# A change to a kernel

A Trainium2 kernel in raw Bass. Each change is traced through the code before it is run; then its result is given, and at the end why.

## The kernel

This version passes the check below.

~~~python
from contextlib import ExitStack
import concourse.bass as bass
from concourse import mybir
F32 = mybir.dt.float32
BF16 = mybir.dt.bfloat16
FP16 = mybir.dt.float16
I32 = mybir.dt.int32
ALU = mybir.AluOpType
ACT = mybir.ActivationFunctionType
AX = mybir.AxisListType
P = 128
PARTS = 3
BANK = 512
CHUNK_E = 8
QUARTERS = 4
ROWS = 125
SELECTED = 14
AHEAD = 10
MADE_AHEAD = 2
HIGH_AT, LOW_AT = 1, 2
LAYER1_AT, LAYER2_AT, LAYER3_AT = 2, 4, 6
def field_order(vocab):
    by_size = sorted(range(len(vocab)), key=lambda f: (vocab[f], f))
    return by_size[:SELECTED] + sorted(by_size[SELECTED:])
def at_least(engine, sem, value):
    if not (isinstance(value, int) and value <= 0):
        engine.wait_ge(sem, value)
def dlrm_tower(nc, ids, ids_by_field, tables, w_inner, dense, w1z, w1d, b1, w2, b2, w3, out):
    B, F = ids.shape
    E = tables[0].shape[1]
    U = w_inner.shape[1]
    KD = dense.shape[0]
    H1 = w1z.shape[1]
    H2 = w2.shape[1]
    M1, M2 = H1 // P, H2 // P
    TILES = B // P
    PAIRS = TILES // 2
    PB = 2 * P
    K = PARTS * F
    CHUNKS = E // CHUNK_E
    CCOLS = CHUNK_E * P
    CQ = CHUNKS // QUARTERS
    EQ = E // QUARTERS
    NS = SELECTED
    NG = F - NS
    GROUPS = NS // 2
    blocks = [tables[j].shape[0] // ROWS for j in range(NS)]
    C = blocks[0]
    assert U == P and K <= P and B % PB == 0 and M1 * PB == 2 * BANK and M2 * PB == BANK
    assert all(tables[j].shape[0] % ROWS == 0 and tables[j].shape[0] <= 2048 for j in range(NS))
    assert all(c == C for c in blocks) and GROUPS == CHUNKS - 1
    with ExitStack() as ctx:
        def sb(name, shape, dt):
            return ctx.enter_context(nc.sbuf_tensor(name, shape, dt))
        def sem(name):
            return ctx.enter_context(nc.semaphore(name))
        def sems(name, n=2):
            return [sem(f"{name}{k}") for k in range(n)]
        scratch = nc.dram_tensor("ids_fp16", [TILES, NS, P], FP16, kind="Internal").ap()
        idx = sb("idx", [P, 2, F], I32)
        emb = sb("emb", [P, 2, NG, E], F32)
        split = sb("split", [P, 2, E, P], BF16)
        moved = sb("moved", [P, 2, E, P], BF16)
        squares = sb("squares", [U, 2, EQ + 1, P], F32)
        table_parts = sb("table_parts", [ROWS, NS, C, PARTS, E], BF16)
        ids_all = sb("ids_all", [P, 2, NS, P], FP16)
        row_int = sb("row_int", [ROWS, C], I32)
        row_of = sb("row_of", [ROWS, C, P], FP16)
        onehot = sb("onehot", [ROWS, 4, 2, C, P], BF16)
        z = sb("z", [U, PB], F32)
        w_rep = sb("w_rep", [K, U], F32)
        w_parts = sb("w_parts", [K, PARTS, U], BF16)
        w1z_sb = sb("w1z_sb", [U, H1], F32)
        w1d_sb = sb("w1d_sb", [KD, H1], F32)
        w2_sb = sb("w2_sb", [P, M1, H2], F32)
        w3_sb = sb("w3_sb", [P, M2], F32)
        b1_sb = sb("b1_sb", [P, M1], F32)
        b2_sb = sb("b2_sb", [P, M2], F32)
        dense_sb = sb("dense_sb", [KD, B], F32)
        h1 = sb("h1", [P, M1, PB], F32)
        h2 = sb("h2", [P, M2, PB], F32)
        y_sb = sb("y_sb", [1, B], F32)
        stage = moved[0:ROWS, :, :, :].rearrange("p k e b -> p (k e b)").bitcast(F32)[:, 0:NS * C * E].rearrange(
            "p (j c e) -> p j c e", j=NS, c=C)
        ids_int = split[0:NS, 0, :, :].rearrange("p e b -> p (e b)").bitcast(I32)[:, 0:B]
        ids_half = split[0:NS, 1, :, :].rearrange("p e b -> p (e b)").bitcast(FP16)[:, 0:B]
        delta = ctx.enter_context(nc.psum_tensor("delta", [P, 2, CCOLS], F32))
        chosen = ctx.enter_context(nc.psum_tensor("chosen", [P, 2, BANK], F32))
        hid = ctx.enter_context(nc.psum_tensor("hid", [P, 2 * BANK], F32))
        hid2 = hid[:, 0:BANK]
        yps = hid[:, BANK:2 * BANK]
        ids_ready = sems("ids_ready")
        ids_int_ready = sem("ids_int_ready")
        ids_half_ready = sem("ids_half_ready")
        ids_scratched = sem("ids_scratched")
        ids_all_ready = sems("ids_all_ready")
        gathered = sems("gathered")
        transposed = sems("transposed")
        rows_counted = sem("rows_counted")
        row_of_ready = sem("row_of_ready")
        table_loaded = sems("table_loaded", GROUPS)
        table_high = sem("table_high")
        table_rest = sem("table_rest")
        table_mid = sem("table_mid")
        table_low = sem("table_low")
        onehot_ready = sem("onehot_ready")
        chosen_ready = sem("chosen_ready")
        chosen_placed = sem("chosen_placed")
        pad_zero = sem("pad_zero")
        w_loaded = sem("w_loaded")
        mlp_loaded = sem("mlp_loaded")
        w_step = sem("w_step")
        high_ready = sem("high_ready")
        rest_ready = sem("rest_ready")
        mid_ready = sem("mid_ready")
        low_ready = sem("low_ready")
        delta_ready = sem("delta_ready")
        squared = sem("squared")
        reduced = sem("reduced")
        hid1_ready = sem("hid1_ready")
        h1_ready = sem("h1_ready")
        hid2_ready = sem("hid2_ready")
        h2_ready = sem("h2_ready")
        y_ready = sem("y_ready")
        y_free = sem("y_free")
        stored = sem("stored")
        gather_gate = sem("gather_gate")
        sync_gate = sem("sync_gate")
        MLP_LOADS = 7
        MAIN = ROWS - ROWS % 16
        block = ctx.enter_context(nc.Block())
        def tile_after(q, k, n):
            return q + (k + n) // 2, (k + n) % 2
        def turn_ahead(q, k, c, n, last):
            d, g = (c + n) // CHUNKS, (c + n) % CHUNKS
            if g == GROUPS or (last and k + d > 1):
                return None
            return (*tile_after(q, k, d), g)
        @block.sync
        def _(sp):
            def load_ids(q, k):
                sp.dma_start(idx[:, k, :], ids[bass.ds(q * PB + k * P, P), :]).then_inc(ids_ready[k], 16)
            def load_ids_all(q, k):
                src = scratch[bass.ds(q * 2 + k, 1), :, :].rearrange("t j b -> (t j b)")
                sp.dma_start(ids_all[:, k, :, :].rearrange("p j b -> p (j b)"),
                             src.partition_broadcast(P)).then_inc(ids_all_ready[k], 16)
            def transpose_tile(q, k):
                sp.wait_ge(low_ready, 2 * q + k + 1)
                sp.sem_inc(sync_gate, 1)
                sp.wait_ge(chosen_placed, (2 * q + k + 1) * GROUPS)
                sp.sem_inc(sync_gate, 1)
                at_least(sp, delta_ready, (2 * q + k - 1) * CHUNKS)
                sp.sem_inc(sync_gate, 1)
                sp.dma_start_transpose(moved[:, k, :, :], split[:, k, :, :].rearrange("b e r -> b (e r)")
                                       ).then_inc(transposed[k], 16)
            def refill(q, k):
                sp.wait_ge(gathered[k], (q + 1) * (16 * NG))
                sp.sem_inc(sync_gate, 1)
                sp.wait_ge(onehot_ready, (2 * q + k + 1) * GROUPS)
                sp.sem_inc(sync_gate, 1)
                load_ids(q + 1, k)
                load_ids_all(q + 1, k)
            def step(q):
                for k in range(2):
                    transpose_tile(q, k)
                    refill(q, k)
            load_ids(0, 0)
            sp.dma_start(ids_int, ids_by_field[0:NS, :]).then_inc(ids_int_ready, 16)
            sp.wait_ge(ids_half_ready, 1)
            sp.dma_start(scratch.rearrange("t j b -> j t b"), ids_half.rearrange("j (t b) -> j t b", b=P)
                         ).then_inc(ids_scratched, 16)
            sp.wait_ge(ids_scratched, 16)
            for k in range(2):
                load_ids_all(0, k)
            load_ids(0, 1)
            for n in range(PARTS):
                sp.dma_start(w_rep[n * F:(n + 1) * F, :], w_inner).then_inc(w_loaded, 16)
            for dst, src in ((w1z_sb[:], w1z), (w1d_sb[:], w1d), (w2_sb[:], w2.rearrange("(k p) n -> p k n", p=P)),
                             (w3_sb[:], w3), (b1_sb[:], b1), (b2_sb[:], b2), (dense_sb[:], dense)):
                sp.dma_start(dst, src).then_inc(mlp_loaded, 16)
            sp.wait_ge(pad_zero, 1)
            step(0)
            with sp.Fori(1, PAIRS - 1) as q:
                step(q)
            for k in range(2):
                transpose_tile(PAIRS - 1, k)
            sp.wait_ge(y_free, PAIRS + 1)
            sp.dma_start(out.rearrange("b n -> n b"), y_sb[:]).then_inc(stored, 16)
            sp.wait_ge(stored, 16)
        @block.gpsimd
        def _(pool):
            def gather_pair(q):
                for k in range(2):
                    pool.wait_ge(ids_ready[k], q * 16 + 16)
                    at_least(pool, low_ready, 2 * q + k - 1)
                    pool.sem_inc(gather_gate, 1)
                    for f in range(NG):
                        nc.gpsimd.indirect_dma_start(
                            emb[:, k, f, :], None, tables[NS + f][:],
                            bass.IndirectOffsetOnAxis(ap=idx[:, k, NS + f:NS + f + 1], axis=0)
                        ).then_inc(gathered[k], 16)
            nc.gpsimd.iota(row_int[:], [[1, C]], base=0, channel_multiplier=C).then_inc(rows_counted, 1)
            gather_pair(0)
            with pool.Fori(1, PAIRS) as q:
                gather_pair(q)
        def gathered_part(k, part):
            at = part * F + NS
            return split[:, k, :, at:at + NG].rearrange("b e f -> b f e")
        @block.scalar
        def _(act):
            def split_high(q, k):
                act.wait_ge(gathered[k], q * (16 * NG) + 16 * NG)
                at_least(act, transposed[k], q * 16)
                nc.scalar.copy(gathered_part(k, 0), emb[:, k, :, :]).then_inc(high_ready, 1)
            def split_mid(q, k):
                act.wait_ge(rest_ready, 2 * q + k + 1)
                nc.scalar.copy(gathered_part(k, 1), emb[:, k, :, :]).then_inc(mid_ready, 1)
            def place_chosen(q, k, g):
                act.wait_ge(chosen_ready, (2 * q + k) * GROUPS + g + 1)
                if g == 0:
                    at_least(act, transposed[k], q * 16)
                dst = split[:, k, :, 0:K].rearrange("b e (n f) -> b f n e", n=PARTS)
                nc.scalar.copy(dst[:, 2 * g:2 * g + 2, :, :],
                               chosen[:, (k + g) % 2, 0:2 * PARTS * E].rearrange("b (j n e) -> b j n e", j=2, n=PARTS)
                               ).then_inc(chosen_placed, 1)
            def square(q, k, c):
                n = (2 * q + k) * CHUNKS + c
                act.wait_ge(delta_ready, n + 1)
                slot = c // CQ % 2
                if c % CQ == 0:
                    at_least(act, reduced, (2 * q + k) * QUARTERS + c // CQ - 1)
                e0 = c % CQ * CHUNK_E
                nc.scalar.activation(squares[:, slot, e0:e0 + CHUNK_E, :].rearrange("u e b -> u (e b)"),
                                     delta[:, c % 2, :], ACT.Square).then_inc(squared, 1)
            def relu1(q):
                act.wait_ge(hid1_ready, q + 1)
                for m in range(M1):
                    nc.scalar.activation(h1[:, m, :], hid[:, m * PB:(m + 1) * PB], ACT.Relu,
                                         bias=b1_sb[:, m:m + 1]).then_inc(h1_ready, 1)
            def relu2(q):
                act.wait_ge(hid2_ready, q + 1)
                for m in range(M2):
                    nc.scalar.activation(h2[:, m, :], hid2[:, m * PB:(m + 1) * PB], ACT.Relu,
                                         bias=b2_sb[:, m:m + 1]).then_inc(h2_ready, 1)
            def copy_y(q):
                act.wait_ge(y_ready, q + 1)
                nc.scalar.copy(y_sb[:, bass.ds(q * PB, PB)], yps[0:1, 0:PB]).then_inc(y_free, 1)
            mlp = {LAYER1_AT: relu1, LAYER2_AT: relu2, LAYER3_AT: copy_y}
            def step(q, first=False, last=False):
                for k in range(2):
                    ahead = not (last and k == 1)
                    for c in range(CHUNKS):
                        if turn := turn_ahead(q, k, c, AHEAD, last):
                            place_chosen(*turn)
                        if not first and k == 0 and c in mlp:
                            mlp[c](q - 1)
                        square(q, k, c)
                        if ahead and c == HIGH_AT:
                            split_high(*tile_after(q, k, 1))
                        if ahead and c == LOW_AT:
                            split_mid(*tile_after(q, k, 1))
            for j in range(NS):
                for rows in (slice(0, MAIN), slice(MAIN, ROWS)):
                    act.dma_start(stage[rows, j, :, :], tables[j].rearrange("(p c) e -> p c e", p=ROWS)[rows, :, :]
                                  ).then_inc(table_loaded[j // 2], 16)
            for g in range(GROUPS + 2):
                if g < GROUPS:
                    act.wait_ge(table_loaded[g], 4 * 16)
                    for j in (2 * g, 2 * g + 1):
                        last = nc.scalar.copy(table_parts[:, j, :, 0, :], stage[:, j, :, :])
                    last.then_inc(table_high, 1)
                if 0 < g <= GROUPS:
                    act.wait_ge(table_rest, g)
                    for j in (2 * g - 2, 2 * g - 1):
                        last = nc.scalar.copy(table_parts[:, j, :, 1, :], stage[:, j, :, :])
                    last.then_inc(table_mid, 1)
                if g == 2:
                    act.wait_ge(pad_zero, 1)
                if g >= 2:
                    place_chosen(0, 0, g - 2)
            split_high(0, 0)
            split_mid(0, 0)
            for n in range(CHUNKS, AHEAD):
                place_chosen(0, 1, n - CHUNKS)
            act.wait_ge(mlp_loaded, 16 * MLP_LOADS)
            act.sem_inc(y_free, 1)
            step(0, first=True)
            with act.Fori(1, PAIRS - 1) as q:
                step(q)
            step(PAIRS - 1, last=True)
            relu1(PAIRS - 1)
            relu2(PAIRS - 1)
            copy_y(PAIRS - 1)
        @block.vector
        def _(dve):
            def split_rest(q, k):
                dve.wait_ge(high_ready, 2 * q + k + 1)
                nc.vector.tensor_tensor(emb[:, k, :, :], emb[:, k, :, :], gathered_part(k, 0),
                                        ALU.subtract).then_inc(rest_ready, 1)
            def split_low(q, k):
                dve.wait_ge(mid_ready, 2 * q + k + 1)
                nc.vector.tensor_tensor(gathered_part(k, 2), emb[:, k, :, :], gathered_part(k, 1),
                                        ALU.subtract).then_inc(low_ready, 1)
            def make_onehot(q, k, g):
                n = (2 * q + k) * GROUPS + g
                if g == 0:
                    dve.wait_ge(ids_all_ready[k], q * 16 + 16)
                at_least(dve, chosen_ready, n - 2)
                for j in (2 * g, 2 * g + 1):
                    last = nc.vector.tensor_tensor(
                        onehot[:, g % 4, j % 2, :, :],
                        ids_all[0:ROWS, k, j, :].unsqueeze(1).to_broadcast([ROWS, C, P]), row_of[:], ALU.is_equal)
                last.then_inc(onehot_ready, 1)
            def reduce_quarter(q, k, r, first=False):
                n = (2 * q + k) * QUARTERS + r
                dve.wait_ge(squared, (2 * q + k) * CHUNKS + (r + 1) * CQ)
                at_least(dve, reduced, n)
                if r == QUARTERS - 1:
                    if not first and k == 0:
                        dve.wait_ge(hid1_ready, q)
                    dst = z[:, k * P:(k + 1) * P]
                else:
                    dst = squares[:, (r + 1) % 2, EQ, :]
                nc.vector.tensor_reduce(dst, squares[:, r % 2, 0:EQ + (r > 0), :].rearrange("u e b -> u b e"),
                                        AX.X, ALU.add).then_inc(reduced, 1)
            def step(q, first=False, last=False):
                for k in range(2):
                    ahead = not (last and k == 1)
                    for c in range(CHUNKS):
                        if turn := turn_ahead(q, k, c, AHEAD + MADE_AHEAD, last):
                            make_onehot(*turn)
                        if ahead and c == HIGH_AT:
                            split_rest(*tile_after(q, k, 1))
                        if ahead and c == LOW_AT:
                            split_low(*tile_after(q, k, 1))
                        if c % CQ == CQ - 1:
                            reduce_quarter(q, k, c // CQ, first)
            dve.wait_ge(ids_int_ready, 16)
            nc.vector.tensor_copy(ids_half, ids_int).then_inc(ids_half_ready, 1)
            dve.wait_ge(rows_counted, 1)
            nc.vector.tensor_copy(row_of[:], row_int[:].unsqueeze(2).to_broadcast([ROWS, C, P])
                                  ).then_inc(row_of_ready, 1)
            dve.wait_ge(row_of_ready, 1)
            dve.wait_ge(ids_scratched, 16)
            nc.vector.memset(split[:, :, :, K:P], 0.0).then_inc(pad_zero, 1)
            for g in range(GROUPS + 1):
                if g < GROUPS:
                    dve.wait_ge(table_high, g + 1)
                    for j in (2 * g, 2 * g + 1):
                        last = nc.vector.tensor_tensor(stage[:, j, :, :], stage[:, j, :, :],
                                                       table_parts[:, j, :, 0, :], ALU.subtract)
                    last.then_inc(table_rest, 1)
                if g > 0:
                    dve.wait_ge(table_mid, g)
                    for j in (2 * g - 2, 2 * g - 1):
                        last = nc.vector.tensor_tensor(table_parts[:, j, :, 2, :], stage[:, j, :, :],
                                                       table_parts[:, j, :, 1, :], ALU.subtract)
                    last.then_inc(table_low, 1)
                    make_onehot(0, 0, g - 1)
            dve.wait_ge(w_loaded, 16 * PARTS)
            done = 0
            for n in range(PARTS):
                nc.vector.tensor_copy(w_parts[:, n, :], w_rep[:]).then_inc(w_step, 1)
                done += 1
                if n < PARTS - 1:
                    dve.wait_ge(w_step, done)
                    nc.vector.tensor_tensor(w_rep[:], w_rep[:], w_parts[:, n, :], ALU.subtract).then_inc(w_step, 1)
                    done += 1
                    dve.wait_ge(w_step, done)
            split_rest(0, 0)
            split_low(0, 0)
            for n in range(CHUNKS, AHEAD + MADE_AHEAD):
                make_onehot(0, 1, n - CHUNKS)
            step(0, first=True)
            with dve.Fori(1, PAIRS - 1) as q:
                step(q)
            step(PAIRS - 1, last=True)
        @block.tensor
        def _(pe):
            def choose(q, k, g):
                n = (2 * q + k) * GROUPS + g
                pe.wait_ge(onehot_ready, n + 1)
                at_least(pe, chosen_placed, n - 1)
                for j in (2 * g, 2 * g + 1):
                    at = j % 2 * PARTS * E
                    for c in range(C):
                        last = nc.tensor.matmul(chosen[:, (k + g) % 2, at:at + PARTS * E], onehot[:, g % 4, j % 2, c, :],
                                                table_parts[:, j, c, :, :].rearrange("p n e -> p (n e)"),
                                                start=(c == 0), stop=(c == C - 1))
                last.then_inc(chosen_ready, 1)
            def product(q, k, c):
                n = (2 * q + k) * CHUNKS + c
                at_least(pe, squared, n - 1)
                for part in range(PARTS):
                    for h in range(CCOLS // BANK):
                        e0 = c * CHUNK_E + h * (BANK // P)
                        last = nc.tensor.matmul(delta[:, c % 2, h * BANK:(h + 1) * BANK], w_parts[:, part, :],
                                                moved[0:K, k, e0:e0 + BANK // P, :].rearrange("r e b -> r (e b)"),
                                                start=(part == 0), stop=(part == PARTS - 1))
                last.then_inc(delta_ready, 1)
            def layer1(q):
                pe.wait_ge(reduced, (q + 1) * (2 * QUARTERS))
                pe.wait_ge(y_free, q + 1)
                for m in range(M1):
                    o = hid[:, m * PB:(m + 1) * PB]
                    nc.tensor.matmul(o, w1z_sb[:, m * P:(m + 1) * P], z[:], start=True, stop=False)
                    last = nc.tensor.matmul(o, w1d_sb[:, m * P:(m + 1) * P], dense_sb[:, bass.ds(q * PB, PB)],
                                            start=False, stop=True)
                last.then_inc(hid1_ready, 1)
            def layer2(q):
                pe.wait_ge(h1_ready, q * M1 + M1)
                for m in range(M2):
                    for j in range(M1):
                        last = nc.tensor.matmul(hid2[:, m * PB:(m + 1) * PB], w2_sb[:, j, m * P:(m + 1) * P],
                                                h1[:, j, :], start=(j == 0), stop=(j == M1 - 1))
                last.then_inc(hid2_ready, 1)
            def layer3(q):
                pe.wait_ge(h2_ready, q * M2 + M2)
                for j in range(M2):
                    last = nc.tensor.matmul(yps[0:1, 0:PB], w3_sb[:, j:j + 1], h2[:, j, :],
                                            start=(j == 0), stop=(j == M2 - 1))
                last.then_inc(y_ready, 1)
            mlp = {LAYER1_AT: layer1, LAYER2_AT: layer2, LAYER3_AT: layer3}
            def step(q, first=False, last=False):
                for k in range(2):
                    for c in range(CHUNKS):
                        if turn := turn_ahead(q, k, c, AHEAD, last):
                            choose(*turn)
                        if not first and k == 0 and c in mlp:
                            mlp[c](q - 1)
                        if c == 0:
                            pe.wait_ge(transposed[k], q * 16 + 16)
                        product(q, k, c)
            for g in range(GROUPS):
                pe.wait_ge(table_low, g + 1)
                choose(0, 0, g)
            for n in range(CHUNKS, AHEAD):
                choose(0, 1, n - CHUNKS)
            pe.wait_ge(w_step, 2 * PARTS - 1)
            pe.wait_ge(mlp_loaded, 16 * MLP_LOADS)
            step(0, first=True)
            with pe.Fori(1, PAIRS - 1) as q:
                step(q)
            step(PAIRS - 1, last=True)
            layer1(PAIRS - 1)
            layer2(PAIRS - 1)
            layer3(PAIRS - 1)
def kernel(**inputs):
    import numpy as np
    import concourse.bacc as bacc
    from concourse.bass_utils import run_bass_kernel_spmd
    nc = bacc.Bacc("TRN2", target_bir_lowering=False, num_devices=1)
    arrays = {}
    def dram(name, a):
        arrays[name] = np.ascontiguousarray(a)
        return nc.dram_tensor(name, a.shape, mybir.dt.from_np(a.dtype), kind="ExternalInput").ap()
    fields = inputs["ids"].shape[1]
    order = field_order([inputs[f"tbl_{f}"].shape[0] for f in range(fields)])
    z_units = inputs["L0_rec_inner_w"].shape[0]
    ids = dram("ids", inputs["ids"][:, order])
    ids_by_field = dram("ids_by_field", inputs["ids"][:, order].T)
    tables = [dram(f"tbl_{f}", inputs[f"tbl_{f}"]) for f in order]
    w_inner = dram("w_inner", inputs["L0_rec_inner_w"][:, order].T)
    dense = dram("dense", inputs["dense_ctx"].T)
    w1z = dram("w1z", inputs["W_top1"][:z_units])
    w1d = dram("w1d", inputs["W_top1"][z_units:])
    b1 = dram("b1", inputs["b_top1"].reshape(-1, P).T)
    w2 = dram("w2", inputs["W_top2"])
    b2 = dram("b2", inputs["b_top2"].reshape(-1, P).T)
    w3 = dram("w3", inputs["W_top3"].reshape(-1, P).T)
    out = nc.dram_tensor("out", (inputs["ids"].shape[0], 1), F32, kind="ExternalOutput").ap()
    dlrm_tower(nc, ids, ids_by_field, tables, w_inner, dense, w1z, w1d, b1, w2, b2, w3, out)
    r = run_bass_kernel_spmd(nc, [arrays], core_ids=[0])
    return r.results[0]["out"]
~~~

## The check

Each version is built for the chip and then run in the instruction-level simulator with its race detector on. The run must end, and the outputs must be finite and agree with the reference within bounds. A version can fail by a data race, a semaphore race, a deadlock, NaN or inf, wrong values, a read of memory that it has not written, or a refusal by the build. The simulator fills memory that was never written with NaN and refuses most reads of bytes that still belong to an earlier tile.

## Change 1, to the kernel above

~~~diff
--- before.py
+++ after.py
@@ -14,8 +14,8 @@
 CHUNK_E = 8
 QUARTERS = 4
 ROWS = 125
-SELECTED = 14
-AHEAD = 10
+SELECTED = 16
+AHEAD = 14
 MADE_AHEAD = 2
 HIGH_AT, LOW_AT = 1, 2
 LAYER1_AT, LAYER2_AT, LAYER3_AT = 2, 4, 6
@@ -25,7 +25,7 @@
 def at_least(engine, sem, value):
     if not (isinstance(value, int) and value <= 0):
         engine.wait_ge(sem, value)
-def dlrm_tower(nc, ids, ids_by_field, tables, w_inner, dense, w1z, w1d, b1, w2, b2, w3, out):
+def dlrm_tower(nc, ids, ids_by_field, selected, tables, w_inner, dense, w1z, w1d, b1, w2, b2, w3, out):
     B, F = ids.shape
     E = tables[0].shape[1]
     U = w_inner.shape[1]
@@ -44,11 +44,16 @@
     NS = SELECTED
     NG = F - NS
     GROUPS = NS // 2
-    blocks = [tables[j].shape[0] // ROWS for j in range(NS)]
-    C = blocks[0]
+    group_tables = [t[j:j + 2] for t in selected for j in range(0, t.shape[0], 2)]
+    blocks = [t.shape[1] // ROWS for t in group_tables]
+    block_at = [2 * sum(blocks[:g]) for g in range(GROUPS + 1)]
+    kinds = sorted(set(blocks))
+    CMAX = max(blocks)
+    MADE_SLOTS = 4
+    BEFORE = MADE_SLOTS - (GROUPS % MADE_SLOTS > 0)
     assert U == P and K <= P and B % PB == 0 and M1 * PB == 2 * BANK and M2 * PB == BANK
-    assert all(tables[j].shape[0] % ROWS == 0 and tables[j].shape[0] <= 2048 for j in range(NS))
-    assert all(c == C for c in blocks) and GROUPS == CHUNKS - 1
+    assert all(t.shape[0] == 2 and t.shape[1] % ROWS == 0 and t.shape[1] <= 2048 for t in group_tables)
+    assert len(group_tables) == GROUPS and CHUNKS - 1 <= GROUPS <= CHUNKS
     with ExitStack() as ctx:
         def sb(name, shape, dt):
             return ctx.enter_context(nc.sbuf_tensor(name, shape, dt))
@@ -62,11 +67,11 @@
         split = sb("split", [P, 2, E, P], BF16)
         moved = sb("moved", [P, 2, E, P], BF16)
         squares = sb("squares", [U, 2, EQ + 1, P], F32)
-        table_parts = sb("table_parts", [ROWS, NS, C, PARTS, E], BF16)
+        table_parts = sb("table_parts", [ROWS, block_at[GROUPS], PARTS, E], BF16)
         ids_all = sb("ids_all", [P, 2, NS, P], FP16)
-        row_int = sb("row_int", [ROWS, C], I32)
-        row_of = sb("row_of", [ROWS, C, P], FP16)
-        onehot = sb("onehot", [ROWS, 4, 2, C, P], BF16)
+        row_int = sb("row_int", [ROWS, len(kinds), CMAX], I32)
+        row_of = sb("row_of", [ROWS, len(kinds), CMAX, P], FP16)
+        onehot = sb("onehot", [ROWS, MADE_SLOTS, 2, CMAX, P], BF16)
         z = sb("z", [U, PB], F32)
         w_rep = sb("w_rep", [K, U], F32)
         w_parts = sb("w_parts", [K, PARTS, U], BF16)
@@ -80,8 +85,14 @@
         h1 = sb("h1", [P, M1, PB], F32)
         h2 = sb("h2", [P, M2, PB], F32)
         y_sb = sb("y_sb", [1, B], F32)
-        stage = moved[0:ROWS, :, :, :].rearrange("p k e b -> p (k e b)").bitcast(F32)[:, 0:NS * C * E].rearrange(
-            "p (j c e) -> p j c e", j=NS, c=C)
+        stage_a = moved[0:ROWS, :, :, :].rearrange("p k e b -> p (k e b)").bitcast(F32).rearrange(
+            "p (n e) -> p n e", e=E)
+        stage_b = squares[0:ROWS, :, :, :].rearrange("p k e b -> p (k e b)").rearrange("p (n e) -> p n e", e=E)
+        in_a = sum(block_at[g + 1] <= 2 * P // 2 for g in range(GROUPS))
+        def stage(g, n=1):
+            if g < in_a:
+                return stage_a[:, block_at[g]:block_at[g + n], :]
+            return stage_b[:, block_at[g] - block_at[in_a]:block_at[g + n] - block_at[in_a], :]
         ids_int = split[0:NS, 0, :, :].rearrange("p e b -> p (e b)").bitcast(I32)[:, 0:B]
         ids_half = split[0:NS, 1, :, :].rearrange("p e b -> p (e b)").bitcast(FP16)[:, 0:B]
         delta = ctx.enter_context(nc.psum_tensor("delta", [P, 2, CCOLS], F32))
@@ -127,13 +138,26 @@
         gather_gate = sem("gather_gate")
         sync_gate = sem("sync_gate")
         MLP_LOADS = 7
+        cuts = {0, 1, 2, 4, in_a, GROUPS} | {sum(t.shape[0] // 2 for t in selected[:n]) for n in range(len(selected))}
+        cuts = sorted(cuts)
+        load_sets = [(a, b - a) for a, b in zip(cuts, cuts[1:])]
+        set_starts = [a for a, _ in load_sets]
         MAIN = ROWS - ROWS % 16
+        def set_tables(g, n):
+            for t in selected:
+                if g < t.shape[0] // 2:
+                    return t[2 * g:2 * (g + n)]
+                g -= t.shape[0] // 2
         block = ctx.enter_context(nc.Block())
         def tile_after(q, k, n):
             return q + (k + n) // 2, (k + n) % 2
+        def mlp_run(q, k):
+            return (q, 0, PB) if k is None else (q + k, k * P, P)
+        def bank_of(k, g):
+            return (k * GROUPS + g) % 2
         def turn_ahead(q, k, c, n, last):
             d, g = (c + n) // CHUNKS, (c + n) % CHUNKS
-            if g == GROUPS or (last and k + d > 1):
+            if g >= GROUPS or (last and k + d > 1):
                 return None
             return (*tile_after(q, k, d), g)
         @block.sync
@@ -184,7 +208,7 @@
                 step(q)
             for k in range(2):
                 transpose_tile(PAIRS - 1, k)
-            sp.wait_ge(y_free, PAIRS + 1)
+            sp.wait_ge(y_free, PAIRS + 2)
             sp.dma_start(out.rearrange("b n -> n b"), y_sb[:]).then_inc(stored, 16)
             sp.wait_ge(stored, 16)
         @block.gpsimd
@@ -196,10 +220,11 @@
                     pool.sem_inc(gather_gate, 1)
                     for f in range(NG):
                         nc.gpsimd.indirect_dma_start(
-                            emb[:, k, f, :], None, tables[NS + f][:],
+                            emb[:, k, f, :], None, tables[f][:],
                             bass.IndirectOffsetOnAxis(ap=idx[:, k, NS + f:NS + f + 1], axis=0)
                         ).then_inc(gathered[k], 16)
-            nc.gpsimd.iota(row_int[:], [[1, C]], base=0, channel_multiplier=C).then_inc(rows_counted, 1)
+            for n, c in enumerate(kinds):
+                nc.gpsimd.iota(row_int[:, n, 0:c], [[1, c]], base=0, channel_multiplier=c).then_inc(rows_counted, 1)
             gather_pair(0)
             with pool.Fori(1, PAIRS) as q:
                 gather_pair(q)
@@ -221,7 +246,7 @@
                     at_least(act, transposed[k], q * 16)
                 dst = split[:, k, :, 0:K].rearrange("b e (n f) -> b f n e", n=PARTS)
                 nc.scalar.copy(dst[:, 2 * g:2 * g + 2, :, :],
-                               chosen[:, (k + g) % 2, 0:2 * PARTS * E].rearrange("b (j n e) -> b j n e", j=2, n=PARTS)
+                               chosen[:, bank_of(k, g), 0:2 * PARTS * E].rearrange("b (j n e) -> b j n e", j=2, n=PARTS)
                                ).then_inc(chosen_placed, 1)
             def square(q, k, c):
                 n = (2 * q + k) * CHUNKS + c
@@ -232,19 +257,22 @@
                 e0 = c % CQ * CHUNK_E
                 nc.scalar.activation(squares[:, slot, e0:e0 + CHUNK_E, :].rearrange("u e b -> u (e b)"),
                                      delta[:, c % 2, :], ACT.Square).then_inc(squared, 1)
-            def relu1(q):
-                act.wait_ge(hid1_ready, q + 1)
+            def relu1(q, k=None):
+                r, _, w = mlp_run(q, k)
+                act.wait_ge(hid1_ready, r + 1)
                 for m in range(M1):
-                    nc.scalar.activation(h1[:, m, :], hid[:, m * PB:(m + 1) * PB], ACT.Relu,
+                    nc.scalar.activation(h1[:, m, 0:w], hid[:, m * PB:m * PB + w], ACT.Relu,
                                          bias=b1_sb[:, m:m + 1]).then_inc(h1_ready, 1)
-            def relu2(q):
-                act.wait_ge(hid2_ready, q + 1)
+            def relu2(q, k=None):
+                r, _, w = mlp_run(q, k)
+                act.wait_ge(hid2_ready, r + 1)
                 for m in range(M2):
-                    nc.scalar.activation(h2[:, m, :], hid2[:, m * PB:(m + 1) * PB], ACT.Relu,
+                    nc.scalar.activation(h2[:, m, 0:w], hid2[:, m * PB:m * PB + w], ACT.Relu,
                                          bias=b2_sb[:, m:m + 1]).then_inc(h2_ready, 1)
-            def copy_y(q):
-                act.wait_ge(y_ready, q + 1)
-                nc.scalar.copy(y_sb[:, bass.ds(q * PB, PB)], yps[0:1, 0:PB]).then_inc(y_free, 1)
+            def copy_y(q, k=None):
+                r, at, w = mlp_run(q, k)
+                act.wait_ge(y_ready, r + 1)
+                nc.scalar.copy(y_sb[:, bass.ds(q * PB + at, w)], yps[0:1, 0:w]).then_inc(y_free, 1)
             mlp = {LAYER1_AT: relu1, LAYER2_AT: relu2, LAYER3_AT: copy_y}
             def step(q, first=False, last=False):
                 for k in range(2):
@@ -254,26 +282,27 @@
                             place_chosen(*turn)
                         if not first and k == 0 and c in mlp:
                             mlp[c](q - 1)
+                        if last and k == 1 and c in mlp:
+                            mlp[c](q, 0)
                         square(q, k, c)
                         if ahead and c == HIGH_AT:
                             split_high(*tile_after(q, k, 1))
                         if ahead and c == LOW_AT:
                             split_mid(*tile_after(q, k, 1))
-            for j in range(NS):
+            for g, n in load_sets:
                 for rows in (slice(0, MAIN), slice(MAIN, ROWS)):
-                    act.dma_start(stage[rows, j, :, :], tables[j].rearrange("(p c) e -> p c e", p=ROWS)[rows, :, :]
-                                  ).then_inc(table_loaded[j // 2], 16)
+                    act.dma_start(stage(g, n)[rows].rearrange("p (j c) e -> p j (c e)", j=2 * n),
+                                  set_tables(g, n).rearrange("j (p c) e -> p j (c e)", p=ROWS)[rows]
+                                  ).then_inc(table_loaded[g], 16)
             for g in range(GROUPS + 2):
                 if g < GROUPS:
-                    act.wait_ge(table_loaded[g], 4 * 16)
-                    for j in (2 * g, 2 * g + 1):
-                        last = nc.scalar.copy(table_parts[:, j, :, 0, :], stage[:, j, :, :])
-                    last.then_inc(table_high, 1)
+                    if g in set_starts:
+                        act.wait_ge(table_loaded[g], 2 * 16)
+                    nc.scalar.copy(table_parts[:, block_at[g]:block_at[g + 1], 0, :], stage(g)).then_inc(table_high, 1)
                 if 0 < g <= GROUPS:
                     act.wait_ge(table_rest, g)
-                    for j in (2 * g - 2, 2 * g - 1):
-                        last = nc.scalar.copy(table_parts[:, j, :, 1, :], stage[:, j, :, :])
-                    last.then_inc(table_mid, 1)
+                    nc.scalar.copy(table_parts[:, block_at[g - 1]:block_at[g], 1, :], stage(g - 1)
+                                   ).then_inc(table_mid, 1)
                 if g == 2:
                     act.wait_ge(pad_zero, 1)
                 if g >= 2:
@@ -281,16 +310,17 @@
             split_high(0, 0)
             split_mid(0, 0)
             for n in range(CHUNKS, AHEAD):
-                place_chosen(0, 1, n - CHUNKS)
+                if turn := turn_ahead(0, 0, 0, n, False):
+                    place_chosen(*turn)
             act.wait_ge(mlp_loaded, 16 * MLP_LOADS)
             act.sem_inc(y_free, 1)
             step(0, first=True)
             with act.Fori(1, PAIRS - 1) as q:
                 step(q)
             step(PAIRS - 1, last=True)
-            relu1(PAIRS - 1)
-            relu2(PAIRS - 1)
-            copy_y(PAIRS - 1)
+            relu1(PAIRS - 1, 1)
+            relu2(PAIRS - 1, 1)
+            copy_y(PAIRS - 1, 1)
         @block.vector
         def _(dve):
             def split_rest(q, k):
@@ -305,11 +335,13 @@
                 n = (2 * q + k) * GROUPS + g
                 if g == 0:
                     dve.wait_ge(ids_all_ready[k], q * 16 + 16)
-                at_least(dve, chosen_ready, n - 2)
-                for j in (2 * g, 2 * g + 1):
+                at_least(dve, chosen_ready, n + 1 - BEFORE)
+                c = blocks[g]
+                for j in range(2):
                     last = nc.vector.tensor_tensor(
-                        onehot[:, g % 4, j % 2, :, :],
-                        ids_all[0:ROWS, k, j, :].unsqueeze(1).to_broadcast([ROWS, C, P]), row_of[:], ALU.is_equal)
+                        onehot[:, g % MADE_SLOTS, j, 0:c, :],
+                        ids_all[0:ROWS, k, 2 * g + j, :].unsqueeze(1).to_broadcast([ROWS, c, P]),
+                        row_of[:, kinds.index(c), 0:c, :], ALU.is_equal)
                 last.then_inc(onehot_ready, 1)
             def reduce_quarter(q, k, r, first=False):
                 n = (2 * q + k) * QUARTERS + r
@@ -337,25 +369,24 @@
                             reduce_quarter(q, k, c // CQ, first)
             dve.wait_ge(ids_int_ready, 16)
             nc.vector.tensor_copy(ids_half, ids_int).then_inc(ids_half_ready, 1)
-            dve.wait_ge(rows_counted, 1)
-            nc.vector.tensor_copy(row_of[:], row_int[:].unsqueeze(2).to_broadcast([ROWS, C, P])
-                                  ).then_inc(row_of_ready, 1)
-            dve.wait_ge(row_of_ready, 1)
-            dve.wait_ge(ids_scratched, 16)
-            nc.vector.memset(split[:, :, :, K:P], 0.0).then_inc(pad_zero, 1)
+            dve.wait_ge(rows_counted, len(kinds))
+            for n, c in enumerate(kinds):
+                nc.vector.tensor_copy(row_of[:, n, 0:c, :], row_int[:, n, 0:c].unsqueeze(2).to_broadcast([ROWS, c, P])
+                                      ).then_inc(row_of_ready, 1)
+            dve.wait_ge(row_of_ready, len(kinds))
             for g in range(GROUPS + 1):
                 if g < GROUPS:
                     dve.wait_ge(table_high, g + 1)
-                    for j in (2 * g, 2 * g + 1):
-                        last = nc.vector.tensor_tensor(stage[:, j, :, :], stage[:, j, :, :],
-                                                       table_parts[:, j, :, 0, :], ALU.subtract)
-                    last.then_inc(table_rest, 1)
+                    nc.vector.tensor_tensor(stage(g), stage(g), table_parts[:, block_at[g]:block_at[g + 1], 0, :],
+                                            ALU.subtract).then_inc(table_rest, 1)
+                if g == 1:
+                    dve.wait_ge(ids_scratched, 16)
+                    nc.vector.memset(split[:, :, :, K:P], 0.0).then_inc(pad_zero, 1)
                 if g > 0:
                     dve.wait_ge(table_mid, g)
-                    for j in (2 * g - 2, 2 * g - 1):
-                        last = nc.vector.tensor_tensor(table_parts[:, j, :, 2, :], stage[:, j, :, :],
-                                                       table_parts[:, j, :, 1, :], ALU.subtract)
-                    last.then_inc(table_low, 1)
+                    before = slice(block_at[g - 1], block_at[g])
+                    nc.vector.tensor_tensor(table_parts[:, before, 2, :], stage(g - 1), table_parts[:, before, 1, :],
+                                            ALU.subtract).then_inc(table_low, 1)
                     make_onehot(0, 0, g - 1)
             dve.wait_ge(w_loaded, 16 * PARTS)
             done = 0
@@ -370,7 +401,8 @@
             split_rest(0, 0)
             split_low(0, 0)
             for n in range(CHUNKS, AHEAD + MADE_AHEAD):
-                make_onehot(0, 1, n - CHUNKS)
+                if turn := turn_ahead(0, 0, 0, n, False):
+                    make_onehot(*turn)
             step(0, first=True)
             with dve.Fori(1, PAIRS - 1) as q:
                 step(q)
@@ -381,12 +413,14 @@
                 n = (2 * q + k) * GROUPS + g
                 pe.wait_ge(onehot_ready, n + 1)
                 at_least(pe, chosen_placed, n - 1)
-                for j in (2 * g, 2 * g + 1):
-                    at = j % 2 * PARTS * E
-                    for c in range(C):
-                        last = nc.tensor.matmul(chosen[:, (k + g) % 2, at:at + PARTS * E], onehot[:, g % 4, j % 2, c, :],
-                                                table_parts[:, j, c, :, :].rearrange("p n e -> p (n e)"),
-                                                start=(c == 0), stop=(c == C - 1))
+                for j in range(2):
+                    at = j * PARTS * E
+                    for c in range(blocks[g]):
+                        last = nc.tensor.matmul(chosen[:, bank_of(k, g), at:at + PARTS * E],
+                                                onehot[:, g % MADE_SLOTS, j, c, :],
+                                                table_parts[:, block_at[g] + j * blocks[g] + c, :, :].rearrange(
+                                                    "p n e -> p (n e)"),
+                                                start=(c == 0), stop=(c == blocks[g] - 1))
                 last.then_inc(chosen_ready, 1)
             def product(q, k, c):
                 n = (2 * q + k) * CHUNKS + c
@@ -398,26 +432,29 @@
                                                 moved[0:K, k, e0:e0 + BANK // P, :].rearrange("r e b -> r (e b)"),
                                                 start=(part == 0), stop=(part == PARTS - 1))
                 last.then_inc(delta_ready, 1)
-            def layer1(q):
-                pe.wait_ge(reduced, (q + 1) * (2 * QUARTERS))
-                pe.wait_ge(y_free, q + 1)
+            def layer1(q, k=None):
+                r, at, w = mlp_run(q, k)
+                pe.wait_ge(reduced, (2 * q + 1 + (k is None or k)) * QUARTERS)
+                pe.wait_ge(y_free, r + 1)
                 for m in range(M1):
-                    o = hid[:, m * PB:(m + 1) * PB]
-                    nc.tensor.matmul(o, w1z_sb[:, m * P:(m + 1) * P], z[:], start=True, stop=False)
-                    last = nc.tensor.matmul(o, w1d_sb[:, m * P:(m + 1) * P], dense_sb[:, bass.ds(q * PB, PB)],
+                    o = hid[:, m * PB:m * PB + w]
+                    nc.tensor.matmul(o, w1z_sb[:, m * P:(m + 1) * P], z[:, at:at + w], start=True, stop=False)
+                    last = nc.tensor.matmul(o, w1d_sb[:, m * P:(m + 1) * P], dense_sb[:, bass.ds(q * PB + at, w)],
                                             start=False, stop=True)
                 last.then_inc(hid1_ready, 1)
-            def layer2(q):
-                pe.wait_ge(h1_ready, q * M1 + M1)
+            def layer2(q, k=None):
+                r, _, w = mlp_run(q, k)
+                pe.wait_ge(h1_ready, r * M1 + M1)
                 for m in range(M2):
                     for j in range(M1):
-                        last = nc.tensor.matmul(hid2[:, m * PB:(m + 1) * PB], w2_sb[:, j, m * P:(m + 1) * P],
-                                                h1[:, j, :], start=(j == 0), stop=(j == M1 - 1))
+                        last = nc.tensor.matmul(hid2[:, m * PB:m * PB + w], w2_sb[:, j, m * P:(m + 1) * P],
+                                                h1[:, j, 0:w], start=(j == 0), stop=(j == M1 - 1))
                 last.then_inc(hid2_ready, 1)
-            def layer3(q):
-                pe.wait_ge(h2_ready, q * M2 + M2)
+            def layer3(q, k=None):
+                r, _, w = mlp_run(q, k)
+                pe.wait_ge(h2_ready, r * M2 + M2)
                 for j in range(M2):
-                    last = nc.tensor.matmul(yps[0:1, 0:PB], w3_sb[:, j:j + 1], h2[:, j, :],
+                    last = nc.tensor.matmul(yps[0:1, 0:w], w3_sb[:, j:j + 1], h2[:, j, 0:w],
                                             start=(j == 0), stop=(j == M2 - 1))
                 last.then_inc(y_ready, 1)
             mlp = {LAYER1_AT: layer1, LAYER2_AT: layer2, LAYER3_AT: layer3}
@@ -428,6 +465,8 @@
                             choose(*turn)
                         if not first and k == 0 and c in mlp:
                             mlp[c](q - 1)
+                        if last and k == 1 and c in mlp:
+                            mlp[c](q, 0)
                         if c == 0:
                             pe.wait_ge(transposed[k], q * 16 + 16)
                         product(q, k, c)
@@ -435,16 +474,17 @@
                 pe.wait_ge(table_low, g + 1)
                 choose(0, 0, g)
             for n in range(CHUNKS, AHEAD):
-                choose(0, 1, n - CHUNKS)
+                if turn := turn_ahead(0, 0, 0, n, False):
+                    choose(*turn)
             pe.wait_ge(w_step, 2 * PARTS - 1)
             pe.wait_ge(mlp_loaded, 16 * MLP_LOADS)
             step(0, first=True)
             with pe.Fori(1, PAIRS - 1) as q:
                 step(q)
             step(PAIRS - 1, last=True)
-            layer1(PAIRS - 1)
-            layer2(PAIRS - 1)
-            layer3(PAIRS - 1)
+            layer1(PAIRS - 1, 1)
+            layer2(PAIRS - 1, 1)
+            layer3(PAIRS - 1, 1)
 def kernel(**inputs):
     import numpy as np
     import concourse.bacc as bacc
@@ -459,7 +499,10 @@
     z_units = inputs["L0_rec_inner_w"].shape[0]
     ids = dram("ids", inputs["ids"][:, order])
     ids_by_field = dram("ids_by_field", inputs["ids"][:, order].T)
-    tables = [dram(f"tbl_{f}", inputs[f"tbl_{f}"]) for f in order]
+    sizes = sorted({inputs[f"tbl_{f}"].shape[0] for f in order[:SELECTED]})
+    selected = [dram(f"selected_{v}", np.stack([inputs[f"tbl_{f}"] for f in order[:SELECTED]
+                                                if inputs[f"tbl_{f}"].shape[0] == v])) for v in sizes]
+    tables = [dram(f"tbl_{f}", inputs[f"tbl_{f}"]) for f in order[SELECTED:]]
     w_inner = dram("w_inner", inputs["L0_rec_inner_w"][:, order].T)
     dense = dram("dense", inputs["dense_ctx"].T)
     w1z = dram("w1z", inputs["W_top1"][:z_units])
@@ -469,6 +512,6 @@
     b2 = dram("b2", inputs["b_top2"].reshape(-1, P).T)
     w3 = dram("w3", inputs["W_top3"].reshape(-1, P).T)
     out = nc.dram_tensor("out", (inputs["ids"].shape[0], 1), F32, kind="ExternalOutput").ap()
-    dlrm_tower(nc, ids, ids_by_field, tables, w_inner, dense, w1z, w1d, b1, w2, b2, w3, out)
+    dlrm_tower(nc, ids, ids_by_field, selected, tables, w_inner, dense, w1z, w1d, b1, w2, b2, w3, out)
     r = run_bass_kernel_spmd(nc, [arrays], core_ids=[0])
     return r.results[0]["out"]
~~~

### Trace

1. Hunks in order.
- Constants: `SELECTED` 14→16, `AHEAD` 10→14. A `selected` argument is added, along with `group_tables`, `blocks`, `block_at`, `kinds`, `CMAX`, `MADE_SLOTS`, `BEFORE` and new asserts.
- SBUF: `table_parts`, `row_int`, `row_of` and `onehot` are reshaped. `stage` becomes a function over `moved` (`stage_a`) and `squares` (`stage_b`).
- Helpers: `cuts`, `load_sets`, `set_tables`, `mlp_run`, `bank_of`, and `g >= GROUPS` in `turn_ahead`.
- Sync: the final wait is `PAIRS + 2`.
- Pool: tables are indexed from 0, with one iota per kind.
- Scalar: the bank comes from `bank_of`, `relu1`/`relu2`/`copy_y` take a half, and table loads go by set on `table_loaded[g]`.
- Vector: one-hot sizes vary per group, the `chosen_ready` wait uses `BEFORE`, and the pad memset moves to `g == 1`.
- Tensor: `choose` loops over `blocks[g]`, and the last pair's MLP runs in two halves.
- Host: `np.stack` by size.

2. Constants. The old assert `GROUPS == CHUNKS - 1` with 14 tables gives CHUNKS = 8, E = 64, CQ = 2, EQ = 16. From the asserts, M1 = 4, M2 = 2, H1 = 512, H2 = 256. GROUPS is now 8, and `CHUNKS - 1 <= GROUPS <= CHUNKS` holds. The table sizes, F and B are not printed.

3. PSUM slots. `bank_of(k, g)` = (8k+g)%2 = n%2. `choose` waits `chosen_placed >= n - 1`, which covers the reader of n-2 in that bank. A group writes 2·3·64 = 384 floats, inside 512. `delta` uses 4 banks, `chosen` 2 and `hid` 2: eight in all.

4. Does a one-hot slot get overwritten early? The slot is g%4 = n%4, and BEFORE = 4 since 8%4 = 0. The wait is `chosen_ready >= n - 3`, so group n-4 has been consumed. That line closes it.

5. Run ahead. The tensor prologue chooses tile 0 g0..7 and tile 1 g0..5. Step (0,0) gives c=0 → tile 1 g6, c=1 → g7, c=2 → tile 2 g0. `place_chosen(1,0,0)` waits `transposed[0] >= 16`, so `split` slot 0 has been read. Vector makes tile 1 whole in its prologue; its last wait is `chosen_ready >= 12`, and the tensor prologue reaches 14. At tile t, chunk c, it waits for 8t+c+13, which the tensor engine supplied two chunks earlier. No cycle.

6. Is `ids_all` refilled in time? Vector at (0,0), c=0 makes tile 2 and waits `ids_all_ready[0] >= 32`. `refill(0,0)` needs transpose 0 (`low_ready` 1, `chosen_placed` 8), `gathered[0]` and `onehot_ready >= 8`, all produced in prologues. At (0,1), `refill(0,1)` needs `chosen_placed` 16 and `low_ready` 2, both reached during step (0,0). In the last pair only d = 1 with k = 0 survives, which finishes tile (PAIRS-1, 1) g6 and g7.

7. Table prologue. At iteration g, scalar waits `table_rest` g and then places g-2. Vector at g-1 has supplied `table_low` g-1 and one-hot g-2. `pad_zero` comes at vector g=1 after `ids_scratched`, before `table_mid`, so scalar's wait at g==2 ends. The id views in `split` are read before the memset, because the scratch DMA waited on `ids_half_ready`.

8. Staging. `in_a` counts groups ending within 128 blocks, and `moved` holds 8192/64 = 128. `squares` holds 2·17·128/64 = 68. The first `square` follows `delta_ready`, and the tensor engine had waited `table_low` up to 8. The transpose into `moved` waits `chosen_placed >= 8`, which also follows it. Each load set has two DMAs, and the wait is the full `2 * 16`.

9. MLP halves. `y_free` reaches PAIRS before the last pair. The k=0 half waits r+1 = PAIRS, and the k=1 half PAIRS+1 after `copy_y` of the first half. The final value is 1+(PAIRS-1)+2 = PAIRS+2, matching sync. `layer1` of half 0 waits `reduced` (2q+1)·4 and reads `z[:, 0:128]`, while vector later writes columns 128..255. `h1_ready` and `h2_ready` count runs by r, consistently.

10. Sizes that the code implies. The old `assert all(c == C ...)` makes the first 14 tables equal, and the old stage needed 14·C ≤ 128, so C ≤ 9. `kinds` and `stage_b` are of use only if a further pair is larger and the total passes 128 blocks. The natural reading with `ROWS = 125` and the 2048 bound is 14 tables of 1000 (C = 8) and a pair of 2000 (16). This is an inference: `block_at[8]` = 112 + 32 = 144, `in_a` = 7, CMAX = 16.

11. Does SBUF still hold it? Bytes per partition:
- `split` 32768, `moved` 32768, `squares` 17408.
- `table_parts` 144·384 = 55296, `ids_all` 8192, `row_int` 128, `row_of` 2·16·256 = 8192.
- `onehot` 4·2·16·256 = 32768.
- `z` 1024, `w_rep` 512, `w_parts` 768, `w1z_sb` 2048, `w1d_sb` 2048, `w2_sb` 4096, small biases and `w3_sb` 32, `h1` 4096, `h2` 2048.

These sum to 204192. `idx` and `emb` add 8F + 512(F-16), which is 5328 at F = 26, giving 209520. `dense_sb` and `y_sb` add 8B.

12. The Trainium skill's SBUF page gives 224 KiB active less 16 KiB descriptor scratch, about 208 KiB = 212992 bytes. A `Fori(1, PAIRS - 1)` with a body trip needs B ≥ 768. At B = 1024 the sum is 217712, 4720 over; at B = 2048 it is 225904. Even F = 18 with B = 1024 gives 213552. The growth over the passing version is 34816 bytes, mostly the doubled `onehot` and larger `table_parts`; the old sum, 174704 + 8B, fitted.

13. Weighing. Slots, waits and final counts all close, so no race, deadlock or wrong value is found. The space sum exceeds the usable size under the likely table sizes and any likely batch, and it would be met first, at allocation. The uncertainty is the unprinted table sizes and B: a smaller second kind would fit and probably pass. The forecast is a build refusal for lack of SBUF.

Verdict before the run: the build refuses it (chance of passing: 40 in 100).

### Result

The version passed the check.

## Why change 1 passed

A near version deadlocked:

~~~text
DeadlockException: Deadlock detected!
simulate(): machine quiescent with 9 timeline(s) still parked — deadlock:
  The program has branches, so an instruction said to be still to come may never run.
  Core 0: DVE is stuck at I-2827 (FusedRegOps, just before kernel.py:341): ids_all_ready0 (Sem105) is 128 and must be >= 144. Everything found on this core that adds to it has run; SP I-138 (DMACopy, kernel.py:169) is the last in program order.
  Core 0: ACT is stuck at I-883 (Activation, kernel.py:264): hid1_ready (Sem139) is 6 and must be >= 7. PE I-2630 (Matmult, kernel.py:442) would add 1, but comes 8 instructions after I-2622, where PE is stuck; 2 more instructions would add to it.
[cut]
~~~

From that version to this one:

~~~diff
--- before.py
+++ after.py
@@ -16,5 +16,5 @@
 ROWS = 125
 SELECTED = 16
-AHEAD = 15
+AHEAD = 14
 MADE_AHEAD = 2
 HIGH_AT, LOW_AT = 1, 2
~~~

The change raises the vector engine's lead to `AHEAD + MADE_AHEAD` = 16, exactly two tiles of `CHUNKS` = 8. The riskiest trip is the last one of `dve.Fori(1, PAIRS - 1)`, because `turn_ahead` drops overruns only under `last`.

At `k = 1`, `c = 7`, 7 + 16 = 23 gives `d = 2`, `g = 7`, and `tile_after` names the last pair's tile 1, which exists. With `AHEAD = 15` the lead is 17. Then 24 gives `d = 3`, `g = 0`, which is pair `PAIRS`, tile 0.

The message fits: `ids_all_ready0` "is 128 and must be >= 144". By `q * 16 + 16`, 144 asks for pair 8, and 128 is eight loads, pairs 0 to 7, so `PAIRS` = 8. Everything that adds to the semaphore has run.

DVE therefore stops at pair 6, before that tile's last `reduce_quarter`. `layer1(6)` needs `reduced >= 56`, which likely holds PE. ACT then waits for `hid1_ready >= 7` with 6.

The rule comes from the code: inside the loop the largest lead, 7 + `AHEAD + MADE_AHEAD`, must stay below 3 · `CHUNKS`. Slot reuse also holds: `chosen_ready >= n - 3` covers group n-4, the earlier user of the one-hot slot.

On a chip. No chip run of this version is shown, and a pass in the simulator leaves that open.

The trace in hindsight. Steps 10, 12 and 13 went wrong. Step 10 guessed tables of 1000 and 2000 rows, step 11 added up that guess correctly, and step 12 set the sum against 208 KiB. With `PAIRS` = 8, B = 2048, so its F = 26 sum is 225904 bytes: above 212992, yet below 224 KiB (229376). The build accepted the kernel, so either the sizes are smaller or the builder's limit is not the assumed one; the run does not say which. The sum was conditional and could not carry a refusal.

Step 12's growth is also miscounted: on its own sizes it is 34912, not 34816, since `row_int` adds 96, and the old sum is 174608 + 8B.

Step 9 says that `y_free` reaches PAIRS before the last pair. It does so only inside that pair's step, at `k = 0`, `c = 6`, with `copy_y(PAIRS - 2)`; that is still ahead of the first half's `layer1`, so its conclusion stands.

Step 5 checked the first step and step 6 the last pair, but neither checked the last `Fori` trip. Step 5 found no cycle without working out `(c + n) // CHUNKS` for `k = 1`, `c = 7`, where no `last` guard applies. That line and `if g >= GROUPS or (last and k + d > 1)` show both that 16 is safe and that 17 is not.

To carry over. When a change raises a run-ahead constant, work out the furthest tile requested on the last trip of the middle loop, where the end guard is off, and check that something produces it. A space sum built on guessed shapes does not support forecasting a refusal.
